# A change to a kernel

A Trainium2 kernel in raw Bass for eight cores. Each change is traced through the code before it is run; then its result is given, and at the end why.

## The inputs

From the reference program:

~~~python
kernel_name = 'mk_seq_postln_d1_jaxref_2048_223c92'
~~~

The reference program's inputs, by name, type and shape, before any split over the cores:

~~~text
L0_attn_x: float32 [4, 4096, 2048]
L0_attn_W_Q: float32 [2048, 1536]
L0_attn_W_K: float32 [2048, 1536]
L0_attn_W_V: float32 [2048, 1536]
L0_attn_W_O: float32 [1536, 2048]
L0_attn_FK0: float32 [1792, 32]
L0_attn_PK0: float32 [4, 8, 64]
L0_attn_FV0: float32 [1792, 32]
L0_attn_PV0: float32 [4, 8, 64]
L0_attn_FK1: float32 [1024, 64]
L0_attn_PK1: float32 [8, 8, 64]
L0_attn_FV1: float32 [1024, 64]
L0_attn_PV1: float32 [8, 8, 64]
L0_ffn_w_gate: float32 [2048, 8192]
L0_ffn_w_up: float32 [2048, 8192]
L0_ffn_w_down: float32 [8192, 2048]
~~~

## The kernel

This version passes the check below. Parts that the changes do not touch are left out, as marked.

~~~python
import numpy as np
import ml_dtypes
from collections import deque
from contextlib import ExitStack
import concourse.bass as bass
import concourse.mybir as mybir
from concourse.bass_utils import run_bass_kernel_spmd
F32 = mybir.dt.float32
BF16 = mybir.dt.bfloat16
U16 = mybir.dt.uint16
AF = mybir.ActivationFunctionType
ALU = mybir.AluOpType
D = 2048
T = 4096
NCK = 16
HPN = 12
FF = 8192
EPS = 1e-5
ORDER_A = (6, 7, 4, 5, 2, 3, 0, 1)
GA = []
for b_, L_ in enumerate(ORDER_A):
    if L_ % 2 == 0:
# ... lines 23 to 25 left out
NA = len(GA)
GA_OF = {g: n for n, g in enumerate(GA)}
UNITS = [(s, hp) for hp in range(6) for s in range(4)] + [(s, hp) for s in range(4) for hp in range(6, 12)]
UNIT_OF = {w: u for u, w in enumerate(UNITS)}
NU = len(UNITS)
FIRST = [0]
for s_, _ in UNITS:
    FIRST.append(FIRST[-1] + 8 * s_ + 5)
NSTEP = FIRST[-1]
STEP_UNIT = [u for u in range(NU) for _ in range(FIRST[u + 1] - FIRST[u])]
NTASK = 30
def task_of(u):
    return UNITS[u][1] if u < 24 else u - 18
def last_unit(a):
    return 4 * a + 3 if a < 6 else a + 18
def pieces(n):
    s = UNITS[STEP_UNIT[n]][0]
    j = n - FIRST[STEP_UNIT[n]]
    if j < 8 * s:
        return ((j, 0, 512, 0),)
    own, oth = 8 * s, 8 * s + 4
    return (((own, 0, 512, 0),), ((oth, 0, 512, 0),),
            ((own + 1, 128, 384, 0), (own + 3, 384, 128, 384)),
            ((oth + 1, 128, 384, 0), (oth + 3, 384, 128, 384)),
            ((own + 2, 256, 256, 0), (oth + 2, 256, 256, 256)))[j - 8 * s]
def diagonal(n):
    d = n - FIRST[STEP_UNIT[n] + 1] + 5
    return d if d >= 0 else None
MASKED = []
for n_ in range(NSTEP):
    MASKED.append((MASKED[-1] if n_ else 0) + (diagonal(n_) is not None))
def wo_in(fm):
    return 2 if fm < 2 else (6 if fm < 8 else HPN)
WO_OFF = [0, 2048, 4096, 5888, 7680, 9472] + [11264 + 1024 * i for i in range(6)]
def wo_col(ho, fm):
    return WO_OFF[ho] + 128 * fm - (0 if ho < 2 else (256 if ho < 6 else 1024))
def n_atoms(item):
    return {"Q": 16, "K": 16, "V": 16, "norm": 2, "wo": 0, "sum": 16, "ssq": 16}[item[0]] + (
        wo_in(item[2]) if item[0] == "wo" else 0)
LEAD = 100.0
def schedule(rate1=3.3, rate2=2.3, bonus=7.0):
# ... lines 67 to 81 left out
    def emit(*w):
        out.append(w)
    def try_obload():
        while obq:
            s = obq[0]
            last = UNIT_OF[(s, 11)] if s < 3 else UNIT_OF[(3, 10)]
            if ("norm", last) not in done or ("V", 7, 7) not in done or (s == 3 and ("wo", 1, 15) not in done):
                return
            obq.popleft()
            emit("obload", s)
            later.append((now[0] + 30, s))
    def finished(it):
        done.add(it)
        kind = it[0]
        if it == ("Q", 6, 5):
            emit("woload", 0)
        if kind in "QKV" and it[2] == (7 if kind == "V" else 5):
# ... lines 99 to 117 left out
        try_obload()
    def output(force=False):
        while later and (force or later[0][0] <= now[0]):
            s = later.popleft()[1]
            base.extend(("wo", s, fm) for fm in range(16 if s < 3 else 8))
            if s < 3:
                base.extend((("sum", s), ("ssq", s)))
    def start():
# ... lines 126 to 129 left out
        else:
            return False
        cur[1] = 0
        items.append(cur[0])
        if cur[0][0] == "sum":
            for fm in range(4):
                emit("sq", cur[0][1], fm)
        return True
    def pump(q):
        while q > 0:
# ... lines 140 to 153 left out
    def until(what):
        while what not in done:
            pump(1.0)
    def late(force=False):
        while apps and (force or apps[0][0] <= now[0]):
            w = apps.popleft()
            emit(*w[1:])
            if w[1:] == ("app", 0, 15):
                emit("xres", 2)
            if w[1:] == ("app", 1, 15):
                emit("xres", 3)
            if w[1:] == ("app", 2, 15):
                emit("x1store", 2)
    def row(force=False):
        while rows and (force or rows[0][0] <= now[0]) and (
                rows[0][1] == 0 or ("norm", rows[0][1] - 1) in done):
            u = rows.popleft()[1]
            emit("rows", u)
            norms.append((now[0] + 2, u))
    def load(a):
        if a >= 6:
            until(("V", 2 * UNITS[a + 18][0] + 1, 7))
        emit("load", a)
    def values(m):
# ... lines 178 to 181 left out
        if m == FIRST[u + 1] - 1:
            if u >= 3:
                while ("norm", u - 3) not in done:
                    row(True)
                    pump(1.0)
            emit("fo", u)
# ... lines 188 to 195 left out
    def mask(m):
        if diagonal(m) is not None:
            emit("mask", m)
    for n in range(0, NSTEP, 2):
# ... lines 200 to 211 left out
        if n:
            values(n - 2)
            values(n - 1)
    late(True)
    mask(NSTEP - 2)
    mask(NSTEP - 1)
    values(NSTEP - 2)
    values(NSTEP - 1)
    while ("wo", 3, 7) not in done:
        now[0] += 1
        row()
        output(True)
        pump(8.0)
        late(True)
    now[0] += 9
    row(True)
    now[0] += 9
    pump(2.0)
# ... lines 230 to 233 left out
    return out, items
SCHED, ITEMS = schedule()
ITEM_OF = {it: i for i, it in enumerate(ITEMS)}
def build_program():
    nc = bass.Bass("TRN2", target_bir_lowering=False)
    st = ExitStack()
    E = st.enter_context
    dt = nc.dram_tensor
    xb = dt("xb", [8, 128, 8192], F32, kind="ExternalInput").ap()
    w1q = dt("w1q", [128, 4608], F32, kind="ExternalInput").ap()
    w1k = dt("w1k", [128, 4608], F32, kind="ExternalInput").ap()
    w1v = dt("w1v", [128, 4608], F32, kind="ExternalInput").ap()
    w2q = dt("w2q", [128, 12288], F32, kind="ExternalInput").ap()
    w2k = dt("w2k", [128, 12288], F32, kind="ExternalInput").ap()
    w2v = dt("w2v", [128, 12288], F32, kind="ExternalInput").ap()
    wf = dt("wf", [128, 1920], F32, kind="ExternalInput").ap()
    pb0 = dt("pb0", [64, 256], F32, kind="ExternalInput").ap()
    pb1 = dt("pb1", [128, 512], F32, kind="ExternalInput").ap()
    wo = dt("wo", [128, 17408], F32, kind="ExternalInput").ap()
    wg = dt("wg", [64, 128, NCK * 128], F32, kind="ExternalInput").ap()
    wu = dt("wu", [64, 128, NCK * 128], F32, kind="ExternalInput").ap()
    wd = dt("wd", [16, 4, 128, 2048], F32, kind="ExternalInput").ap()
    msk = dt("msk", [128, 1536], BF16, kind="ExternalInput").ap()
    outT = dt("outT", [D, 2048], F32, kind="ExternalOutput").ap()
    kspill = dt("kspill", [HPN, 128, T], BF16, kind="Internal").ap()
    vspill = dt("vspill", [HPN, 128, 32 * 130], BF16, kind="Internal").ap()
    qspill = dt("qspill", [HPN, 128, 2048], BF16, kind="Internal").ap()
    ospill = dt("ospill", [4, HPN, 128, 512], BF16, kind="Internal").ap()
    x1spill = dt("x1spill", [128, 16384], BF16, kind="Internal").ap()
    NCOL = 104160
    ar = E(nc.sbuf_tensor("ar", [128, NCOL], BF16))
    def A(off, cols, r0=0, rows=128):
        return ar[r0:r0 + rows, off:off + cols]
    w2v_o, w2k_o, w2q_o = 0, 12288, 24576
    xblk_o, st_o, ST = 36864, 53248, 10304
    psk_o, psv_o, psq_o = 73856, 80000, 86240
    e_o, fo_o, osp_o, sm_o, rowb_o, msk_o = 89312, 94432, 97504, 99552, 101600, 102624
    w1q_o, w1k_o, w1v_o = st_o, st_o + 4608, st_o + 9216
    wf_o, pb0_o, pb1_o, cb_o = st_o + 13824, st_o + 15744, st_o + 16000, st_o + 16512
    wo_o, mom_o, sq_o, tmp1_o = 24576, 41984, 86240, 88288
    PSQ = (psq_o, e_o)
    OB = (0, 73856, 80000, 73856)
    XR = (45056, 16384)
    RC = 16384
    REG = (0, 16384, 32768, 63488, 79872)
    wring_o, NW = 53248, 5
    ab_o, s_o, mn_o = 49152, 96256, 98304
    sm32 = A(sm_o, 2048, rows=1).bitcast(F32)
    rowb = A(rowb_o, 1024, rows=1)
    mean1 = E(nc.sbuf_tensor("mean1", [128, 128], BF16))
    onesr = E(nc.sbuf_tensor("onesr", [1, 128], BF16))
    ps = E(nc.psum_tensor("ps", [128, 4096], F32))
    def bank(b, rows=128, cols=512, coff=0, r0=0):
        return ps[r0:r0 + rows, 512 * b + coff: 512 * b + coff + cols]
    def banks(b, n):
        return ps[:, b * 512:(b + n) * 512]
    S = lambda n: E(nc.semaphore(n))
    d_wq0, d_wq1, d_wf, d_wk, d_wv = S("d_wq0"), S("d_wq1"), S("d_wf"), S("d_wk"), S("d_wv")
    d_wt2, d_mk, d_wo = S("d_wt2"), S("d_mk"), S("d_wo")
    d_xp = [S("d_xp%d" % i) for i in range(3)]
    d_xb = [S("d_xb0"), S("d_xb1")]
    d_ks, d_vs, d_qs = [S("d_ks0"), S("d_ks1")], [S("d_vs0"), S("d_vs1")], [S("d_qs0"), S("d_qs1")]
    d_st = [S("d_st0"), S("d_st1")]
    d_os = [S("d_os%d" % i) for i in range(4)]
    d_ob, d_xr = [S("d_ob%d" % i) for i in range(4)], [S("d_xr0"), S("d_xr1")]
    d_w = [S("d_w%d" % i) for i in range(NW)]
    d_x1s = S("d_x1s")
    d_x1 = [S("d_x1%d" % i) for i in range(4)]
    d_so = [S("d_so0"), S("d_so1")]
    s_init, s_pg, s_ev = S("s_init"), S("s_pg"), S("s_ev")
    s_sc, s_exp, s_msk, s_av = S("s_sc"), S("s_exp"), S("s_msk"), S("s_av")
    s_fo, s_ln, s_rec = S("s_fo"), S("s_ln"), S("s_rec")
    s_sq, s_ssq, s_mm, s_rs, s_t1, s_app = S("s_sq"), S("s_ssq"), S("s_mm"), S("s_rs"), S("s_t1"), S("s_app")
    s_dv, s_pc, s_si, s_h, s_hs = S("s_dv"), S("s_pc"), S("s_si"), S("s_h"), S("s_hs")
    s_r2, s_q2, s_st2, s_mom, s_ml = S("s_r2"), S("s_q2"), S("s_st2"), S("s_mom"), S("s_ml")
    s_t2, s_ap2 = S("s_t2"), S("s_ap2")
    def f32(off, n):
        return A(off, 2 * n).bitcast(F32)
    def xblk(par):
        return A(xblk_o + par * 8192, 8192)
    def eslot(n):
        return A(e_o + (n % 5) * 1024, 1024)
    def fo(u):
        return A(fo_o + (u % 3) * 1024, 1024, rows=65)
    def kslot(a, kt, hd):
        return A(st_o + (a % 2) * ST + kt * 128, 128, r0=64 * hd, rows=64)
    def vslot(a, kt, hd):
        return A(st_o + (a % 2) * ST + 4096 + kt * 130 + 65 * hd, 65)
    def qslot(u, hd):
        a = task_of(u)
        return A(st_o + (a % 2) * ST + 8256 + (512 * UNITS[u][0] if a < 6 else 0), 512, r0=64 * hd, rows=64)
    def psv(slot):
        return A(psv_o + slot * 3120, 3120)
    def c_buf(b, i):
        return A(cb_o + (b % 2) * 1024 + 512 * i, 512, rows=64 if i == 0 else 128)
    def xres(s, fm):
        return A(XR[s % 2] + fm * 512, 512)
    def sqs(s, fm):
        return A(sq_o + (fm % 4) * 512, 512)
    def ev_item(it):
        return NA + ITEM_OF[it] + 1
    def o_count(k, upto):
        return sum(1 for u in range(upto + 1) if u % 4 == k)
    def w1(base, i, kc):
        return A(base + kc * 256 + i * 128, 128) if i < 2 else A(base + 512 + kc * 512 + (i - 2) * 128, 128)
    def pe_first(t):
        for n, (b, kind, i) in enumerate(GA):
            L = ORDER_A[b]
            x_ = xblk(b % 2)
            g = bank(n % 8)
            def xc(kc, c0=0, w=512):
                return x_[:, kc * 512 + c0: kc * 512 + c0 + w]
# ... lines 346 to 349 left out
            if kind == "Q":
# ... lines 351 to 357 left out
                for kc in range(nk):
                    mm = t.matmul(g, w1(w1q_o, i, kc), xc(kc), start=(kc == 0), stop=(kc == nk - 1))
            elif kind == "c":
                if b == 0 and i == 0:
# ... lines 362 to 364 left out
                for kc in range(lo, 16):
                    mm = t.matmul(bank(n % 8, rows=w), A(off + (kc - lo) * w, w), xc(kc),
                                  start=(kc == lo), stop=(kc == 15))
            elif kind == "K":
# ... lines 369 to 371 left out
                for kc in range(nk - 1):
                    t.matmul(g, w1(w1k_o, i, kc), xc(kc), start=(kc == 0), stop=False)
                if i < 2:
                    t.wait_ge(s_ev, GA_OF[(b, "c", 0)] + 1)
                    t.matmul(g, A(pb0_o + i * 128, 128, rows=32), c_buf(b, 0)[0:32, :], start=False, stop=False)
                else:
                    t.wait_ge(s_ev, GA_OF[(b, "c", 1)] + 1)
                    t.matmul(g, A(pb1_o + (i - 2) * 128, 128, rows=64), c_buf(b, 1)[0:64, :],
                             start=False, stop=False)
                mm = t.matmul(g, w1(w1k_o, i, nk - 1), xc(nk - 1), start=False, stop=True)
            else:
                if b == 0 and i == 0:
# ... lines 384 to 386 left out
                off = w1v_o + 512 * half
                g = bank(n % 8, cols=w)
                for kc in range(nk - 1):
                    t.matmul(g, xc(kc, ts * 128, 128), A(off + kc * w, w), start=(kc == 0), stop=False)
                if half == 0:
                    t.matmul(g, c_buf(b, 0)[32:64, ts * 128:(ts + 1) * 128], A(pb0_o, 256, r0=32, rows=32),
                             start=False, stop=False, tile_position=(32, 0))
                else:
                    t.matmul(g, c_buf(b, 1)[64:128, ts * 128:(ts + 1) * 128], A(pb1_o, 512, r0=64, rows=64),
                             start=False, stop=False, tile_position=(64, 0))
                mm = t.matmul(g, xc(nk - 1, ts * 128, 128), A(off + (nk - 1) * w, w), start=False, stop=True)
            mm.then_inc(s_pg, 1)
    def values_out(slot, ts, h0, nh):
        return psv(slot).rearrange("p (h t j x) -> p h t j x", h=6, t=4, j=2)[:, h0:h0 + nh, ts, :, 0:64]
    def values_in(b, nh):
        return bank(b, cols=128 * nh).rearrange("p (h j x) -> p h j x", h=nh, j=2)
    def dve_first(v):
        v.memset(mean1[:, :], 1.0 / 2048)
# ... lines 405 to 407 left out
        for n, (b, kind, i) in enumerate(GA):
            v.wait_ge(s_pg, n + 1)
            if kind == "Q":
                if i == 0 and b >= 4:
                    v.wait_ge(d_qs[b // 2 % 2], 16)
                ev = v.tensor_copy(A(PSQ[b // 2 % 2] + i * 512, 512), bank(n % 8))
            elif kind == "c":
                ev = v.tensor_copy(c_buf(b, i), bank(n % 8, rows=64 if i == 0 else 128))
            elif kind == "K":
                if i == 0 and b >= 2:
                    v.wait_ge(d_ks[b % 2], 16 * (b // 2))
                ev = v.tensor_copy(A(psk_o + (b % 2) * 3072 + i * 512, 512), bank(n % 8))
            else:
                if i == 0 and b >= 2:
                    v.wait_ge(d_vs[b % 2], 16 * (b // 2))
                h0, nh = (0, 2) if i % 2 == 0 else (2, 4)
                ev = v.tensor_copy(values_out(b % 2, i // 2, h0, nh), values_in(n % 8, nh))
            ev.then_inc(s_ev, 1)
    def store_k(sy, slot, L, h0):
        sy.dma_start(out=kspill[h0:h0 + 6, :, L * 512:(L + 1) * 512].rearrange("h p x -> p h x"),
                     in_=A(psk_o + slot * 3072, 3072).rearrange("p (h x) -> p h x", h=6)).then_inc(d_ks[slot], 16)
    def store_v(sy, slot, L, h0):
        sy.dma_start(out=vspill[h0:h0 + 6, :, L * 520:(L + 1) * 520].rearrange("h p x -> p h x"),
                     in_=psv(slot).rearrange("p (h x) -> p h x", h=6)).then_inc(d_vs[slot], 16)
    def store_q(sy, slot, s, h0):
        sy.dma_start(out=qspill[h0:h0 + 6, :, s * 512:(s + 1) * 512].rearrange("h p x -> p h x"),
                     in_=A(PSQ[slot], 3072).rearrange("p (h x) -> p h x", h=6)).then_inc(d_qs[slot], 16)
    def sp_first(sy):
        sy.dma_start(out=A(msk_o, 1536), in_=msk).then_inc(d_mk, 16)
        for b, L in enumerate(ORDER_A):
            if L % 2 == 0:
                sy.wait_ge(s_ev, GA_OF[(b, "Q", 5)] + 1)
                store_q(sy, b // 2 % 2, L // 2, 0)
            sy.wait_ge(s_ev, GA_OF[(b, "K", 5)] + 1)
            store_k(sy, b % 2, L, 0)
            sy.wait_ge(s_ev, GA_OF[(b, "V", 7)] + 1)
            store_v(sy, b % 2, L, 0)
    def pool_first(p):
        def xpart(L, par, c0, c1):
            return p.dma_start(out=xblk(par)[:, c0 * 512:c1 * 512], in_=xb[L, :, c0 * 512:c1 * 512])
        xpart(ORDER_A[0], 0, 0, 2).then_inc(d_xp[0], 16)
        p.dma_start(out=A(w1q_o, 512), in_=w1q[:, 0:512]).then_inc(d_wq0, 16)
        p.dma_start(out=A(w1q_o + 512, 4096), in_=w1q[:, 512:4608]).then_inc(d_wq1, 16)
        xpart(ORDER_A[0], 0, 2, 8).then_inc(d_xp[1], 16)
        xpart(ORDER_A[0], 0, 8, 16).then_inc(d_xp[2], 16)
        p.dma_start(out=A(wf_o, 1920), in_=wf).then_inc(d_wf, 16)
        p.dma_start(out=A(pb0_o, 256, rows=64), in_=pb0).then_inc(d_wf, 16)
        p.dma_start(out=A(pb1_o, 512), in_=pb1).then_inc(d_wf, 16)
        p.dma_start(out=A(w1k_o, 4608), in_=w1k).then_inc(d_wk, 16)
        p.dma_start(out=A(w1v_o, 4608), in_=w1v).then_inc(d_wv, 16)
        for b in range(1, 8):
            if b >= 2:
                p.wait_ge(s_pg, GA_OF[(b - 2, "V", 7)] + 1)
# ... lines 461 to 464 left out
    def pe_attention(t):
        t.wait_ge(s_ev, NA)
        t.wait_ge(d_wt2, 48)
        for what, *k in SCHED:
            if what == "sc":
                pe_scores(t, k[0])
            elif what == "av":
                pe_values(t, k[0])
            elif what == "atom":
                pe_atom(t, k[0], k[1])
    def pe_scores(t, n):
# ... lines 476 to 482 left out
        for pi, (kt, q0, w, c0) in enumerate(ps_):
            for hd in range(2):
                mm = t.matmul(bank(2 * (n % 2) + hd, cols=w, coff=c0), kslot(a, kt, hd),
                              qslot(u, hd)[:, q0:q0 + w], start=True, stop=True, tile_position=(64 * hd, 0))
        mm.then_inc(s_sc, 1)
    def pe_values(t, n):
        u = STEP_UNIT[n]
# ... lines 490 to 495 left out
        for hd in range(2):
            for pi, (kt, q0, w, c0) in enumerate(ps_):
                mm = t.matmul(bank(6 + hd, rows=65, cols=w, coff=q0), vslot(task_of(u), kt, hd),
                              eslot(n)[:, hd * 512 + c0: hd * 512 + c0 + w], start=(n == FIRST[u]),
                              stop=(n == FIRST[u + 1] - 1 and pi == len(ps_) - 1))
        mm.then_inc(s_av, 1)
    def pe_atom(t, gi, j):
        it = ITEMS[gi]
        kind, last = it[0], j == n_atoms(it) - 1
# ... lines 505 to 507 left out
        if kind in "QKV":
# ... lines 509 to 512 left out
            if kind == "V":
                ts, half = divmod(i, 2)
                w = 512 if half == 0 else 256
                mm = t.matmul(bank(b, cols=w), x_[:, j * 512 + ts * 128: j * 512 + (ts + 1) * 128],
                              A(w2v_o + j * 768 + 512 * half, w), start=(j == 0), stop=last)
            else:
                base = w2q_o if kind == "Q" else w2k_o
                mm = t.matmul(bank(b), A(base + j * 768 + i * 128, 128), x_[:, j * 512:(j + 1) * 512],
                              start=(j == 0), stop=last)
        elif kind == "norm":
            if j == 0:
                t.wait_ge(s_rec, it[1] + 1)
            mm = t.matmul(bank(b, rows=64, r0=64 * j), onesr[0:1, 0:64], rowb[0:1, 512 * j:512 * (j + 1)],
                          start=True, stop=True, tile_position=(0, 64 * j))
        elif kind == "wo":
            _, s, fm = it
# ... lines 529 to 531 left out
            if j == 11 and s == 3 and fm == 8:
                t.wait_ge(s_ev, ev_item(("norm", NU - 1)))
            mm = t.matmul(bank(b), A(wo_o + wo_col(j, fm), 128), A(OB[s] + j * 512, 512),
                          start=(j == 0), stop=last)
        elif kind == "sum":
            if j == 0:
                t.wait_ge(s_ev, ev_item(("wo", it[1], 15)))
            mm = t.matmul(bank(b), mean1[:, :], xres(it[1], j), start=(j == 0), stop=last)
        else:
            t.wait_ge(s_sq, 16 * it[1] + j + 1)
            mm = t.matmul(bank(b), mean1[:, :], sqs(it[1], j), start=(j == 0), stop=last)
            if not last:
                mm.then_inc(s_ssq, 1)
        if last:
            mm.then_inc(s_pg, 1)
    def act_attention(a):
        a.wait_ge(d_qs[1], 32)
        for what, *k in SCHED:
            if what == "exp":
                n = k[0]
                a.wait_ge(s_sc, n + 1)
                if n >= 5:
                    a.wait_ge(s_av, n - 4)
                a.activation(eslot(n), banks(2 * (n % 2), 2), AF.Exp, scale=0.125).then_inc(s_exp, 1)
            elif what == "rows":
                u = k[0]
                a.wait_ge(s_fo, u + 1)
                if u > 0:
                    a.wait_ge(s_rec, u)
                a.activation(sm32, A(fo_o + (u % 3) * 1024, 1024, r0=64, rows=1), AF.Ln).then_inc(s_ln, 1)
                a.wait_ge(s_ln, u + 1)
                if u > 0:
                    a.wait_ge(s_pg, ev_item(("norm", u - 1)))
                a.activation(rowb, sm32, AF.Exp, scale=-1.0).then_inc(s_rec, 1)
            elif what == "rstd":
                s = k[0]
                a.wait_ge(s_ev, ev_item(("ssq", s)))
                a.activation(f32(mom_o + 2048, 512), f32(mom_o + 1024, 512), AF.Ln).then_inc(s_rs, 1)
                a.wait_ge(s_rs, 2 * s + 1)
                a.activation(f32(mom_o + 2048, 512), f32(mom_o + 2048, 512), AF.Exp, scale=-0.5).then_inc(s_rs, 1)
    def dve_attention(v):
        v.wait_ge(d_mk, 16)
        for what, *k in SCHED:
            if what == "mask":
                dve_mask(v, k[0])
            elif what == "fo":
                u = k[0]
                v.wait_ge(s_av, FIRST[u + 1])
                if u >= 3:
                    v.wait_ge(s_ln, u - 2)
                    v.wait_ge(s_ev, ev_item(("norm", u - 3)))
                v.tensor_copy(fo(u), ps[0:65, 3072:4096]).then_inc(s_fo, 1)
            elif what == "evict":
                dve_evict(v, k[0])
            elif what == "sq":
                s, fm = k
                n = 16 * s + fm
                v.wait_ge(s_ev, ev_item(("wo", s, fm)))
                if n == 0:
                    v.wait_ge(d_qs[0], 16 * 6)
                if fm >= 4:
                    v.wait_ge(s_ssq, 15 * s + fm - 3)
                v.tensor_tensor(sqs(s, fm), xres(s, fm), xres(s, fm), ALU.mult).then_inc(s_sq, 1)
            elif what == "mr":
                s = k[0]
                v.wait_ge(s_rs, 2 * s + 2)
                v.tensor_tensor(f32(mom_o, 512), f32(mom_o, 512), f32(mom_o + 2048, 512), ALU.mult).then_inc(s_mm, 1)
            elif what == "app":
                dve_app(v, k[0], k[1])
    def dve_mask(v, n):
        d = diagonal(n)
        kind = (0, 1, 0, 1, 2)[d]
        es = eslot(n).rearrange("p (h c x) -> p h c x", h=2, c=4)
        mk = A(msk_o + kind * 512, 512).rearrange("p (h c x) -> p h c x", h=2, c=2)
        v.wait_ge(s_exp, n + 1)
        if d < 2:
            es, mk = es[:, :, 0, :], mk[:, :, 0, :]
        elif d < 4:
            es = es[:, :, 0:4:3, :]
        else:
            es = es[:, :, 0:4:2, :]
        v.tensor_tensor(es, es, mk, ALU.mult).then_inc(s_msk, 1)
    def dve_evict(v, gi):
        it = ITEMS[gi]
        kind, b = it[0], 4 + gi % 2
        v.wait_ge(s_pg, NA + gi + 1)
        if kind == "Q":
            if it[2] == 0:
                v.wait_ge(d_qs[0], 16 * (2 + it[1] // 2))
            ev = v.tensor_copy(A(psq_o + it[2] * 512, 512), bank(b))
        elif kind == "K":
            if it[2] == 0:
                v.wait_ge(d_ks[it[1] % 2], 16 * (4 + it[1] // 2))
            ev = v.tensor_copy(A(psk_o + (it[1] % 2) * 3072 + it[2] * 512, 512), bank(b))
        elif kind == "V":
            if it[2] == 0:
# ... lines 628 to 630 left out
        elif kind == "norm":
# ... lines 632 to 634 left out
            else:
                o = osp_o + (u % 4) * 512
                if u >= 4:
                    v.wait_ge(d_os[u % 4], 16 * (u // 4))
            v.tensor_tensor(A(o, 512, rows=64), fo(u)[0:64, 0:512], bank(b, rows=64), ALU.mult)
            ev = v.tensor_tensor(A(o, 512, r0=64, rows=64), fo(u)[0:64, 512:1024], bank(b, rows=64, r0=64), ALU.mult)
        elif kind == "wo":
            _, s, fm = it
            if fm == 0:
                v.wait_ge(d_xr[s % 2], 16 * (s // 2 + 1))
            ev = v.tensor_tensor(xres(s, fm), bank(b), xres(s, fm), ALU.add)
        elif kind == "sum":
            s = it[1]
            if s > 0:
                v.wait_ge(s_app, 16 * s)
            v.tensor_copy(f32(mom_o, 512), bank(b)).then_inc(s_ev, 1)
            v.wait_ge(s_ev, ev_item(it))
            v.tensor_tensor(f32(mom_o + 1024, 512), f32(mom_o, 512), f32(mom_o, 512), ALU.mult).then_inc(s_mm, 1)
            return
        else:
            v.wait_ge(s_mm, 2 * it[1] + 1)
            ev = v.scalar_tensor_tensor(f32(mom_o + 1024, 512), bank(b), EPS, f32(mom_o + 1024, 512),
                                        ALU.add, ALU.subtract)
        ev.then_inc(s_ev, 1)
    def dve_app(v, s, fm):
        n = 16 * s + fm
        tmp = f32(tmp1_o, 512)
        if fm == 0:
            v.wait_ge(s_mm, 2 * s + 2)
        if n > 0:
            v.wait_ge(s_app, n)
        v.tensor_tensor(tmp, xres(s, fm), f32(mom_o + 2048, 512), ALU.mult).then_inc(s_t1, 1)
        v.wait_ge(s_t1, n + 1)
        dst = A(REG[0] + fm * 1024 + s * 512, 512) if s < 2 else xres(s, fm)
        v.tensor_tensor(dst, tmp, f32(mom_o, 512), ALU.subtract).then_inc(s_app, 1)
    def store_x1(sy, s):
        sy.wait_ge(s_app, 16 * (s + 1))
        sy.dma_start(out=x1spill.rearrange("p (f t) -> p f t", f=16)[:, :, (s - 2) * 512:(s - 1) * 512],
                     in_=A(XR[s % 2], 8192).rearrange("p (f t) -> p f t", f=16)).then_inc(d_x1s, 16)
# ... lines 674 to 714 left out
        sy.dma_start(out=A(o, nt * 128), in_=kspill[hp, :, 0:nt * 128]).then_inc(d_st[a % 2], 16)
        sy.dma_start(out=A(o + 8256, nq), in_=qspill[hp, :, q0:q0 + nq]).then_inc(d_st[a % 2], 16)
        sy.dma_start(out=A(o + 4096, nt * 130), in_=vspill[hp, :, 0:nt * 130]).then_inc(d_st[a % 2], 16)
# ... lines 718 to 732 left out
        sy.dma_start(out=A(OB[s], 512 * nh).rearrange("p (h q) -> p h q", h=nh),
                     in_=ospill[s, 0:nh].rearrange("h p q -> p h q")).then_inc(d_ob[s], 16)
    def pool_attention(p):
# ... lines 736 to 751 left out
        p.wait_ge(s_av, FIRST[last_unit(NTASK - 2) + 1])
    def x1f(blk, fm):
        return A(REG[blk] + fm * 1024, 1024)
    def hslot(blk, k):
        region = ((2, 3, 4, 1), (2, 3, 4, 0))[blk][k // 16]
        return A(REG[region] + (k % 16) * 1024, 1024)
    def wslot(p_):
        return A(wring_o + (p_ % NW) * 2048, 2048)
    def sqb(fm):
        return A(ab_o + (fm % 2) * 1024, 1024)
    def quarters(blk, fm):
        return (3, 0, 1, 2) if blk == 0 and fm == 15 else (0, 1, 2, 3)
    def moments(blk):
        base = REG[4] if blk == 0 else s_o
        return [f32(base + 2048 * i, 1024) for i in range(3)]
    def ostage(blk, fm):
        base = REG[4] + 6144 if blk == 0 else ab_o
        return f32(base + 2048 * (fm % 2), 1024)
    def pe_ffn(t):
        for blk in range(2):
            for k in range(64):
                K, p = 64 * blk + k, 192 * blk + 2 * k
                b = 4 * (k % 2)
                for w in range(2):
                    t.wait_ge(d_w[(p + w) % NW], 16 * ((p + w) // NW + 1))
                    if blk == 1 and k < 2:
                        t.wait_ge(s_r2, 16) if k == 0 else t.wait_ge(s_mom, 3)
                    elif K >= 2:
                        t.wait_ge(s_si if w == 0 else s_h, K - 1)
# ... lines 781 to 786 left out
                    for kc in range(NCK):
                        if blk == 1 and k == 0 and w == 0 and kc % 4 == 0:
                            t.wait_ge(d_x1[kc // 4], 16)
                        for th in range(2):
                            mm = t.matmul(bank(b + 2 * w + th), wslot(p + w)[:, kc * 128:(kc + 1) * 128],
                                          x1f(blk, kc)[:, th * 512:(th + 1) * 512],
                                          start=(kc == 0), stop=(kc == NCK - 1))
                    mm.then_inc(s_pc, 1)
                if blk == 1 and k == 0:
                    pe_stats(t, 0, 15)
            for fm in range(16):
                b = 2 * (fm % 2)
                if fm == 0:
                    t.wait_ge(s_si, 64 * blk + 63)
                elif fm == 1:
                    t.wait_ge(s_h, 64 * blk + 64)
                    t.wait_ge(s_si, 64 * blk + 64)
                else:
                    t.wait_ge(s_r2, 16 * blk + fm - 1)
                for j, q in enumerate(quarters(blk, fm)):
                    p = 192 * blk + 128 + 4 * fm + j
                    t.wait_ge(d_w[p % NW], 16 * (p // NW + 1))
                    for kk in range(16):
                        k = 16 * q + kk
                        if fm == 0 and kk % 4 == 0:
                            t.wait_ge(s_hs, 16 * blk + k // 4 + 1)
                        for th in range(2):
                            mm = t.matmul(bank(b + th), wslot(p)[:, kk * 128:(kk + 1) * 128],
                                          hslot(blk, k)[:, th * 512:(th + 1) * 512],
                                          start=(j == 0 and kk == 0), stop=(j == 3 and kk == 15))
                    mm.then_inc(s_pc, 1)
                if fm > 0:
                    pe_stats(t, blk, fm - 1)
        pe_stats(t, 1, 15)
    def pe_stats(t, blk, fm):
        t.wait_ge(s_q2, 16 * blk + fm + 1)
        sq = sqb(fm)
        for i, src in enumerate((x1f(blk, fm), sq)):
            for th in range(2):
                mm = t.matmul(bank(4 + 2 * i + th), mean1[:, :], src[:, th * 512:(th + 1) * 512],
                              start=(fm == 0), stop=(fm == 15))
        mm.then_inc(s_st2, 1)
    def act_ffn(a):
        for blk in range(2):
            for k in range(64):
                K, p = 64 * blk + k, 192 * blk + 2 * k
                a.wait_ge(s_pc, p + 1)
                if K >= 2:
                    a.wait_ge(s_h, K - 1)
                a.activation(A(s_o + (k % 2) * 1024, 1024), banks(4 * (k % 2), 2),
                             AF.Silu).then_inc(s_si, 1)
                if blk == 1 and k == 0:
                    act_moments(a, 0)
        act_moments(a, 1)
    def act_moments(a, blk):
        m_, v_, r_ = moments(blk)
        a.wait_ge(s_mom, 4 * blk + 3)
        a.activation(r_, v_, AF.Ln).then_inc(s_ml, 1)
        a.wait_ge(s_ml, 2 * blk + 1)
        a.activation(r_, r_, AF.Exp, scale=-0.5).then_inc(s_ml, 1)
    def dve_moments(v, blk):
        m_, v_, r_ = moments(blk)
        v.wait_ge(s_st2, 16 * (blk + 1))
        v.tensor_copy(m_, banks(4, 2)).then_inc(s_mom, 1)
        v.wait_ge(s_mom, 4 * blk + 1)
        v.tensor_tensor(v_, m_, m_, ALU.mult).then_inc(s_mom, 1)
        v.wait_ge(s_mom, 4 * blk + 2)
        v.scalar_tensor_tensor(v_, banks(6, 2), EPS, v_, ALU.add, ALU.subtract).then_inc(s_mom, 1)
        v.wait_ge(s_ml, 2 * blk + 2)
        v.tensor_tensor(m_, m_, r_, ALU.mult).then_inc(s_mom, 1)
        v.wait_ge(s_mom, 4 * blk + 4)
    def dve_apply(v, blk, fm):
        m_, v_, r_ = moments(blk)
        n = 16 * blk + fm
        xf, o = x1f(blk, fm), ostage(blk, fm)
        if n >= 2:
            v.wait_ge(d_so[fm % 2], 16 * (n // 2))
        v.tensor_tensor(o, xf, r_, ALU.mult).then_inc(s_t2, 1)
        v.wait_ge(s_t2, n + 1)
        v.tensor_tensor(o, o, m_, ALU.subtract).then_inc(s_ap2, 1)
    def dve_ffn(v, dv):
        for blk in range(2):
            for k in range(64):
                K, p = 64 * blk + k, 192 * blk + 2 * k
                i = k % 4
                if blk == 1 and k == 0:
                    dve_sums(v, 0, 15)
                if blk == 0 and k < 3:
                    for fm in range(*((0, 8), (8, 12), (12, 16))[k]):
                        dve_app(v, 3, fm)
                if blk == 0 and k == 3:
                    v.wait_ge(s_app, 64)
                    v.wait_ge(d_x1s, 16)
                v.wait_ge(s_si, K + 1)
                v.wait_ge(s_pc, p + 2)
                if blk == 1 and k == 32:
                    v.wait_ge(d_so[0], 128)
                    v.wait_ge(d_so[1], 128)
                if k == 48:
                    v.wait_ge(s_ap2, 16) if blk == 1 else v.wait_ge(d_x1s, 32)
                v.tensor_tensor(hslot(blk, k), banks(4 * (k % 2) + 2, 2), A(s_o + (k % 2) * 1024, 1024),
                                ALU.mult).then_inc(s_h, 1)
                if blk == 1 and k == 0:
                    dve_moments(v, 0)
                if blk == 1 and 2 <= k < 18:
                    dve_apply(v, 0, k - 2)
                if i < 3:
                    continue
# ... lines 895 to 906 left out
                    v.tensor_tensor(o, x, y, op).then_inc(s_dv, 1)
                    dv += 1
                v.wait_ge(s_dv, dv - 2)
                v.tensor_tensor(m1, m1, m2, ALU.min).then_inc(s_dv, 1)
                v.wait_ge(s_dv, dv)
                v.tensor_tensor(n1, n1, n2, ALU.max).then_inc(s_dv, 1)
                dv += 2
                v.wait_ge(s_dv, dv)
                v.tensor_tensor(m1, m1, n1, ALU.max).then_inc(s_dv, 1)
                dv += 1
                v.wait_ge(s_dv, dv)
                for j in range(4):
                    v.tensor_tensor(ab[j], ab[j], m1, ALU.is_ge).then_inc(s_dv, 1)
                    dv += 1
                for j in range(4):
                    v.wait_ge(s_dv, dv - 3 + j)
                    mul = v.tensor_tensor(h[j], ab[j], h[j], ALU.mult)
                mul.then_inc(s_hs, 1)
            for fm in range(16):
                v.wait_ge(s_pc, 192 * blk + 128 + 4 * (fm + 1))
                v.tensor_tensor(x1f(blk, fm), banks(2 * (fm % 2), 2), x1f(blk, fm), ALU.add).then_inc(s_r2, 1)
                if blk == 1 or fm < 15:
                    dve_sums(v, blk, fm)
        dve_moments(v, 1)
        for fm in range(16):
            dve_apply(v, 1, fm)
    def dve_sums(v, blk, fm):
        n = 16 * blk + fm
        v.wait_ge(s_r2, n + 1)
        if n >= 2:
            v.wait_ge(s_st2, n - 1)
        if fm == 0:
            v.wait_ge(s_hs, 16 * (blk + 1))
        v.tensor_tensor(sqb(fm), x1f(blk, fm), x1f(blk, fm), ALU.mult).then_inc(s_q2, 1)
    def sp_ffn(sy):
        store_x1(sy, 3)
        sy.wait_ge(d_x1s, 32)
        sy.wait_ge(s_pc, 192 - 3)
        for i in range(4):
            sy.dma_start(out=A(REG[1] + i * 4096, 4096), in_=x1spill[:, i * 4096:(i + 1) * 4096]).then_inc(d_x1[i], 16)
        for blk in range(2):
            for fm in range(16):
                sy.wait_ge(s_ap2, 16 * blk + fm + 1)
                sy.dma_start(out=outT[fm * 128:(fm + 1) * 128, blk * 1024:(blk + 1) * 1024],
                             in_=ostage(blk, fm)).then_inc(d_so[fm % 2], 16)
        sy.wait_ge(d_so[0], 16 * 16)
        sy.wait_ge(d_so[1], 16 * 16)
    def pool_ffn(g):
        for blk in range(2):
            for j in range(192):
                p = 192 * blk + j
                if j < 128:
                    src = (wg, wu)[j % 2][j // 2]
                else:
                    fm, q = divmod(j - 128, 4)
                    src = wd[fm, quarters(blk, fm)[q]]
                if p >= NW:
                    g.wait_ge(s_pc, p - NW + 1)
                g.dma_start(out=wslot(p), in_=src).then_inc(d_w[p % NW], 16)
    with nc.Block() as block:
        @block.tensor
        def _(t):
            pe_first(t)
            pe_attention(t)
            pe_ffn(t)
        @block.vector
        def _(v):
            dve_first(v)
            dve_attention(v)
            dve_ffn(v, 0)
        @block.scalar
        def _(a):
            act_attention(a)
            act_ffn(a)
        @block.sync
        def _(sy):
            sp_first(sy)
            sp_attention(sy)
            sp_ffn(sy)
        @block.gpsimd
        def _(p):
            pool_first(p)
            pool_attention(p)
            pool_ffn(p)
    return nc, st
_PERM = None
def _perm():
    global _PERM
    if _PERM is None:
        p = np.arange(FF)
        _PERM = 4 * (p % 2048) + (p // 2048)
    return _PERM
def _wtiles(w):
    r = w.reshape(NCK, 128, 64, 128).transpose(2, 1, 0, 3).reshape(64, 128, NCK * 128)
    return np.ascontiguousarray(r[_fill()])
def _fill():
    k = np.arange(64)
    return k // 4 + 16 * (k % 4)
def _wdown(w):
    r = w.reshape(64, 128, 16, 128)[_fill()].reshape(4, 16, 128, 16, 128)
    return np.ascontiguousarray(r.transpose(3, 0, 2, 1, 4).reshape(16, 4, 128, 2048))
def _blockdiag(P):
    nh, r, dk = P.shape
    out = np.zeros((nh * r, nh * dk), np.float32)
    for h in range(nh):
        out[h * r:(h + 1) * r, h * dk:(h + 1) * dk] = P[h]
    return out
def _masks(parity):
    tri = (np.arange(128)[:, None] <= np.arange(128)[None, :]).astype(np.float32)
    oth = np.full((128, 128), float(parity), np.float32)
    out = np.zeros((128, 3, 2, 2, 128), np.float32)
    for kind, (m0, m1) in enumerate(((tri, tri), (oth, oth), (tri, oth))):
        out[:, kind, :, 0] = m0[:, None]
        out[:, kind, :, 1] = m1[:, None]
    return out.reshape(128, 1536).astype(ml_dtypes.bfloat16)
def _chunks(w):
    c = w.shape[0] // 128
    return w.reshape(c, 128, -1).transpose(1, 0, 2).reshape(128, -1)
def _tier01(w):
    return np.ascontiguousarray(np.concatenate([_chunks(w[:256, :256]), _chunks(w[:1024, 256:768])], 1))
def _tier2(w):
    return np.ascontiguousarray(_chunks(w[:, 768:]))
def _tiles(parity):
    out = []
    for g in range(4):
        own = [2 * (4 * g + i) + parity for i in range(4)]
        out += own + [2 * (4 * g + i) + 1 - parity for i in range(4)]
    return out
_CACHE = {}
def prep_inputs(L0_attn_x, L0_attn_W_Q, L0_attn_W_K, L0_attn_W_V, L0_attn_W_O,
                L0_attn_FK0, L0_attn_PK0, L0_attn_FV0, L0_attn_PV0,
                L0_attn_FK1, L0_attn_PK1, L0_attn_FV1, L0_attn_PV1,
                L0_ffn_w_gate, L0_ffn_w_up, L0_ffn_w_down):
    n = lambda a: np.asarray(a, np.float32)
    x = n(L0_attn_x)
    perm = _perm()
    wf = np.concatenate([_chunks(np.concatenate([n(L0_attn_FK0), n(L0_attn_FV0)], 1)),
                         _chunks(np.concatenate([n(L0_attn_FK1), n(L0_attn_FV1)], 1))], 1)
    w = n(L0_attn_W_O)
    wo = np.concatenate([w[128 * h:128 * (h + 1), (0 if h < 2 else (256 if h < 6 else 1024)):]
                         for h in range(HPN)], 1)
    shared = dict(
        w1q=_tier01(n(L0_attn_W_Q)), w1k=_tier01(n(L0_attn_W_K)), w1v=_tier01(n(L0_attn_W_V)),
        w2q=_tier2(n(L0_attn_W_Q)), w2k=_tier2(n(L0_attn_W_K)), w2v=_tier2(n(L0_attn_W_V)),
        wf=np.ascontiguousarray(wf),
        pb0=np.concatenate([_blockdiag(n(L0_attn_PK0)), _blockdiag(n(L0_attn_PV0))], 0),
        pb1=np.concatenate([_blockdiag(n(L0_attn_PK1)), _blockdiag(n(L0_attn_PV1))], 0),
        wo=np.ascontiguousarray(wo),
        wg=_wtiles(n(L0_ffn_w_gate)[:, perm]),
        wu=_wtiles(n(L0_ffn_w_up)[:, perm]),
        wd=_wdown(n(L0_ffn_w_down)[perm, :]),
    )
    in_maps = []
    for c in range(8):
        b, par = c // 2, c % 2
        xt = x[b].reshape(32, 128, D)[_tiles(par)].reshape(8, 512, NCK, 128)
        in_maps.append(dict(shared, xb=np.ascontiguousarray(xt.transpose(0, 3, 2, 1)).reshape(8, 128, 8192),
                            msk=_masks(par)))
    return in_maps
def kernel(**inputs):
    in_maps = prep_inputs(**inputs)
    if "nc" not in _CACHE:
        nc, st = build_program()
        _CACHE["nc"] = nc
        _CACHE["st"] = st
    res = run_bass_kernel_spmd(_CACHE["nc"], in_maps, core_ids=list(range(8)))
    return assemble(res.results)
def assemble(results):
    out = np.empty((4, 32, 128, D), np.float32)
    for c in range(8):
        o = np.asarray(results[c]["outT"])
        out[c // 2, c % 2::2] = o.T.reshape(16, 128, D)
    return out.reshape(4, T, D)
~~~

## The check

Each version is built for the chip and then run in the instruction-level simulator with its race detector on. The run must end, and the outputs must be finite and agree with the reference within bounds. A version can fail by a data race, a semaphore race, a deadlock, NaN or inf, wrong values, a read of memory that it has not written, or a refusal by the build. The simulator fills memory that was never written with NaN and refuses most reads of bytes that still belong to an earlier tile.

## Change 1, to the kernel above

~~~diff
--- before.py
+++ after.py
@@ -254,6 +254,7 @@
     wu = dt("wu", [64, 128, NCK * 128], F32, kind="ExternalInput").ap()
     wd = dt("wd", [16, 4, 128, 2048], F32, kind="ExternalInput").ap()
     msk = dt("msk", [128, 1536], BF16, kind="ExternalInput").ap()
+    eyes = dt("eyes", [128, 256], BF16, kind="ExternalInput").ap()
     outT = dt("outT", [D, 2048], F32, kind="ExternalOutput").ap()
     kspill = dt("kspill", [HPN, 128, T], BF16, kind="Internal").ap()
     vspill = dt("vspill", [HPN, 128, 32 * 130], BF16, kind="Internal").ap()
@@ -282,6 +283,7 @@
     rowb = A(rowb_o, 1024, rows=1)
     mean1 = E(nc.sbuf_tensor("mean1", [128, 128], BF16))
     onesr = E(nc.sbuf_tensor("onesr", [1, 128], BF16))
+    eye = E(nc.sbuf_tensor("eye", [128, 256], BF16))
     ps = E(nc.psum_tensor("ps", [128, 4096], F32))
     def bank(b, rows=128, cols=512, coff=0, r0=0):
         return ps[r0:r0 + rows, 512 * b + coff: 512 * b + coff + cols]
@@ -300,13 +302,14 @@
     d_x1s = S("d_x1s")
     d_x1 = [S("d_x1%d" % i) for i in range(4)]
     d_so = [S("d_so0"), S("d_so1")]
+    d_sl = [S("d_sl%d" % i) for i in range(4)]
     s_init, s_pg, s_ev = S("s_init"), S("s_pg"), S("s_ev")
     s_sc, s_exp, s_msk, s_av = S("s_sc"), S("s_exp"), S("s_msk"), S("s_av")
     s_fo, s_ln, s_rec = S("s_fo"), S("s_ln"), S("s_rec")
     s_sq, s_ssq, s_mm, s_rs, s_t1, s_app = S("s_sq"), S("s_ssq"), S("s_mm"), S("s_rs"), S("s_t1"), S("s_app")
     s_dv, s_pc, s_si, s_h, s_hs = S("s_dv"), S("s_pc"), S("s_si"), S("s_h"), S("s_hs")
     s_r2, s_q2, s_st2, s_mom, s_ml = S("s_r2"), S("s_q2"), S("s_st2"), S("s_mom"), S("s_ml")
-    s_t2, s_ap2 = S("s_t2"), S("s_ap2")
+    s_t2, s_ap2, s_hl, s_xm = S("s_t2"), S("s_ap2"), S("s_hl"), S("s_xm")
     def f32(off, n):
         return A(off, 2 * n).bitcast(F32)
     def xblk(par):
@@ -434,6 +437,7 @@
                      in_=A(PSQ[slot], 3072).rearrange("p (h x) -> p h x", h=6)).then_inc(d_qs[slot], 16)
     def sp_first(sy):
         sy.dma_start(out=A(msk_o, 1536), in_=msk).then_inc(d_mk, 16)
+        sy.dma_start(out=eye[:, :], in_=eyes).then_inc(d_mk, 16)
         for b, L in enumerate(ORDER_A):
             if L % 2 == 0:
                 sy.wait_ge(s_ev, GA_OF[(b, "Q", 5)] + 1)
@@ -570,7 +574,7 @@
                 a.wait_ge(s_rs, 2 * s + 1)
                 a.activation(f32(mom_o + 2048, 512), f32(mom_o + 2048, 512), AF.Exp, scale=-0.5).then_inc(s_rs, 1)
     def dve_attention(v):
-        v.wait_ge(d_mk, 16)
+        v.wait_ge(d_mk, 32)
         for what, *k in SCHED:
             if what == "mask":
                 dve_mask(v, k[0])
@@ -818,6 +822,7 @@
                 if fm > 0:
                     pe_stats(t, blk, fm - 1)
         pe_stats(t, 1, 15)
+        pe_last(t)
     def pe_stats(t, blk, fm):
         t.wait_ge(s_q2, 16 * blk + fm + 1)
         sq = sqb(fm)
@@ -837,7 +842,7 @@
                              AF.Silu).then_inc(s_si, 1)
                 if blk == 1 and k == 0:
                     act_moments(a, 0)
-        act_moments(a, 1)
+        act_moments_last(a)
     def act_moments(a, blk):
         m_, v_, r_ = moments(blk)
         a.wait_ge(s_mom, 4 * blk + 3)
@@ -855,6 +860,48 @@
         v.wait_ge(s_ml, 2 * blk + 2)
         v.tensor_tensor(m_, m_, r_, ALU.mult).then_inc(s_mom, 1)
         v.wait_ge(s_mom, 4 * blk + 4)
+    def olast(fm):
+        return f32(REG[4] + 2048 * (fm % 4), 1024)
+    def mean_part(i):
+        return A(REG[3] + 1024 * i, 1024)
+    LASTB = (0, 2, 6, 4)
+    def pe_last(t):
+        for fm in range(16):
+            b = LASTB[fm % 4]
+            if fm == 0:
+                t.wait_ge(s_hl, 2)
+            if fm == 2:
+                t.wait_ge(s_mom, 5)
+            if fm >= 4:
+                t.wait_ge(s_ap2, 16 + fm - 3)
+            for th in range(2):
+                cols = slice(th * 512, (th + 1) * 512)
+                t.matmul(bank(b + th), eye[:, 0:128], x1f(1, fm)[:, cols], start=True, stop=False)
+                t.matmul(bank(b + th), eye[:, 128:256], mean_part(0)[:, cols], start=False, stop=False)
+                mm = t.matmul(bank(b + th), eye[:, 128:256], mean_part(1)[:, cols], start=False, stop=True)
+            mm.then_inc(s_xm, 1)
+    def act_moments_last(a):
+        m_, v_, r_ = moments(1)
+        a.wait_ge(s_st2, 32)
+        a.activation(v_, banks(4, 2), AF.Square).then_inc(s_ml, 1)
+        a.wait_ge(s_mom, 5)
+        a.activation(r_, v_, AF.Ln).then_inc(s_ml, 1)
+        a.wait_ge(s_ml, 4)
+        a.activation(r_, r_, AF.Exp, scale=-0.5).then_inc(s_ml, 1)
+    def dve_last(v):
+        m_, v_, r_ = moments(1)
+        v.wait_ge(s_st2, 32)
+        v.tensor_copy(mean_part(0), banks(4, 2)).then_inc(s_hl, 1)
+        v.wait_ge(s_ml, 3)
+        v.scalar_tensor_tensor(v_, banks(6, 2), EPS, v_, ALU.add, ALU.subtract).then_inc(s_mom, 1)
+        v.wait_ge(s_hl, 1)
+        v.tensor_tensor(mean_part(1), banks(4, 2), mean_part(0), ALU.subtract).then_inc(s_hl, 1)
+        v.wait_ge(s_ml, 5)
+        for fm in range(16):
+            if fm >= 4:
+                v.wait_ge(d_sl[fm % 4], 16 * (fm // 4))
+            v.wait_ge(s_xm, fm + 1)
+            v.tensor_tensor(olast(fm), banks(LASTB[fm % 4], 2), r_, ALU.mult).then_inc(s_ap2, 1)
     def dve_apply(v, blk, fm):
         m_, v_, r_ = moments(blk)
         n = 16 * blk + fm
@@ -927,9 +974,7 @@
                 v.tensor_tensor(x1f(blk, fm), banks(2 * (fm % 2), 2), x1f(blk, fm), ALU.add).then_inc(s_r2, 1)
                 if blk == 1 or fm < 15:
                     dve_sums(v, blk, fm)
-        dve_moments(v, 1)
-        for fm in range(16):
-            dve_apply(v, 1, fm)
+        dve_last(v)
     def dve_sums(v, blk, fm):
         n = 16 * blk + fm
         v.wait_ge(s_r2, n + 1)
@@ -944,13 +989,16 @@
         sy.wait_ge(s_pc, 192 - 3)
         for i in range(4):
             sy.dma_start(out=A(REG[1] + i * 4096, 4096), in_=x1spill[:, i * 4096:(i + 1) * 4096]).then_inc(d_x1[i], 16)
-        for blk in range(2):
-            for fm in range(16):
-                sy.wait_ge(s_ap2, 16 * blk + fm + 1)
-                sy.dma_start(out=outT[fm * 128:(fm + 1) * 128, blk * 1024:(blk + 1) * 1024],
-                             in_=ostage(blk, fm)).then_inc(d_so[fm % 2], 16)
-        sy.wait_ge(d_so[0], 16 * 16)
-        sy.wait_ge(d_so[1], 16 * 16)
+        for fm in range(16):
+            sy.wait_ge(s_ap2, fm + 1)
+            sy.dma_start(out=outT[fm * 128:(fm + 1) * 128, 0:1024], in_=ostage(0, fm)).then_inc(d_so[fm % 2], 16)
+        for fm in range(16):
+            sy.wait_ge(s_ap2, 16 + fm + 1)
+            sy.dma_start(out=outT[fm * 128:(fm + 1) * 128, 1024:2048], in_=olast(fm)).then_inc(d_sl[fm % 4], 16)
+        for i in range(2):
+            sy.wait_ge(d_so[i], 16 * 8)
+        for i in range(4):
+            sy.wait_ge(d_sl[i], 16 * 4)
     def pool_ffn(g):
         for blk in range(2):
             for j in range(192):
@@ -1045,7 +1093,9 @@
     w = n(L0_attn_W_O)
     wo = np.concatenate([w[128 * h:128 * (h + 1), (0 if h < 2 else (256 if h < 6 else 1024)):]
                          for h in range(HPN)], 1)
+    eyes = np.concatenate([np.eye(128), np.full((128, 128), -1 / 128)], 1)
     shared = dict(
+        eyes=eyes.astype(ml_dtypes.bfloat16),
         w1q=_tier01(n(L0_attn_W_Q)), w1k=_tier01(n(L0_attn_W_K)), w1v=_tier01(n(L0_attn_W_V)),
         w2q=_tier2(n(L0_attn_W_Q)), w2k=_tier2(n(L0_attn_W_K)), w2v=_tier2(n(L0_attn_W_V)),
         wf=np.ascontiguousarray(wf),
~~~

### Trace

1. The hunks in order.
   - DRAM input `eyes` [128, 256] BF16.
   - SBUF tensor `eye` [128, 256] BF16.
   - Semaphores `d_sl[0..3]`, `s_hl`, `s_xm`.
   - `sp_first` adds a DMA into `eye` on `d_mk`; the wait in `dve_attention` rises from 16 to 32.
   - `pe_ffn` ends with `pe_last`: matmuls into banks 0-7.
   - `act_ffn` ends with `act_moments_last`: Square from banks 4-5, then Ln and Exp.
   - New helpers: `olast` at REG[4], `mean_part` at REG[3], `LASTB`, `dve_last`.
   - `dve_ffn` calls `dve_last` in place of `dve_moments(v, 1)` and sixteen `dve_apply`.
   - `sp_ffn` splits the stores: `ostage(0, fm)` on `d_so`, `olast` on `d_sl`.
   - The host builds the identity beside a block of -1/128.

2. Does the space hold? `ar` takes 104160 * 2 = 208320 bytes per partition, `mean1` and `onesr` 256 each, `eye` 512. The total is 209344. The Trainium skill's SBUF page gives about 208 KiB usable, so about 3,500 bytes remain. Named semaphores rise by six to 77, below the 256 on the core, of which some are reserved.

3. Is `eye` written before PE reads it? Both DMAs count on `d_mk`, and `v.wait_ge(d_mk, 32)` needs both in full. PE's first read follows `t.wait_ge(s_hl, 2)`, incremented by DVE long after that wait. The host array has the declared shape and dtype. Closed.

4. Semaphore bases on entry to the tail. `dve_moments(v, 0)` leaves `s_mom` at 4; `act_moments(a, 0)` leaves `s_ml` at 2; sixteen `dve_apply(v, 0, ..)` leave `s_ap2` at 16; the last `pe_stats` takes `s_st2` to 32. Then Square makes `s_ml` 3, scalar_tensor_tensor makes `s_mom` 5, Ln 4, Exp 5. The waits `s_ml` 3, `s_mom` 5, `s_ml` 4 and `s_ml` 5 match in that order, with no cycle: Square needs only `s_st2`, and DVE's second instruction needs Square. Each of these semaphores has one incrementing engine.

5. SBUF overlap of the new buffers.
   - `mean_part` covers columns 63488 to 65536, which are `hslot(1, 16)` and `hslot(1, 17)`. Their PE reads precede the last `pe_stats`, and `v.wait_ge(s_st2, 32)` follows it. The weight ring ends at 53248 + 10240 = 63488, so it does not touch them.
   - `v_` of `moments(1)` is 98304 to 100352, at `mn_o`. ACT now writes it first. `s_st2` 32 follows `s_q2` 32, which DVE issues after its min/max work; the uses of `mn_o` are in partly left-out lines, but they precede that point on DVE.
   - `olast` covers 79872 to 88064, over `hslot(1, 32..39)` and the even `ostage(0, ..)` at 86016. PE's reads are done, and `v.wait_ge(d_so[0], 128)` at blk 1, k 32 drained the eight even stores.

6. `pe_last` bank reuse by hand.
   - fm 0 and 1 use banks 0-3, whose residual adds finished before DVE raised `s_hl` to 2.
   - fm 2 uses banks 6-7 after `s_mom` 5, the scalar_tensor_tensor that read them.
   - fm 3 uses banks 4-5. DVE's subtract is covered by `s_hl` 2, and Square by DVE's `s_ml` 3 wait before that subtract.
   - fm 4 waits `s_ap2` 17, which is `olast(0)` leaving bank 0. fm 15 waits 28, which is fm 11 leaving banks 4-5.
   
   Each group starts with `start=True` and stops before the next in that bank. No PE write meets a reader.

7. Values. Every column of `mean1` is 1/2048, so all 128 partitions of banks 4-5 hold the same mean. The -1/128 block sums 128 equal rows to minus the high part, then minus the low part. With the identity term, PSUM holds x minus mean, and DVE multiplies by `r_`. The low part is the mean minus its BF16 rounding, so precision is kept. The operands are legal: each DVE instruction has one PSUM input, and Square reads two banks as Silu does.

8. Stores. `olast` slot fm % 4 at fm 4 waits `d_sl[0]` 16, and at fm 15 waits `d_sl[3]` 48. Each semaphore has one store in flight at a time, since the next apply waits for the last. The end waits are 64 on each `d_sl` and 128 on each `d_so`, equal to four and eight stores. Closed.

9. Who reads banks 4-5 first, and when? ACT: `a.wait_ge(s_st2, 32)` then `a.activation(v_, banks(4, 2), AF.Square)`. DVE: `v.wait_ge(s_st2, 32)` then `v.tensor_copy(mean_part(0), banks(4, 2))`. Both are released by the same increment. Does anything order them? DVE's `s_ml` 3 wait stands after the copy, so it orders only the later scalar_tensor_tensor and subtract. ACT does not wait on `s_hl` at all. So nothing stands between the two reads.

10. Are two reads harmless? The bytes do not change, so an ordinary memory race rule would let them pass. The Trainium skill's PSUM page says otherwise for banks: two different engines on one bank and quadrant at once raise PSUM_COLLISION, reads against reads included, and ScalarE read with VectorE read was measured to do so. Both instructions cover all 128 partitions and the same 1024 columns, from the same start, so they overlap in time. The removed `dve_moments(v, 1)` kept every read of banks 4-7 on DVE, so the conflict is new.

11. Is a similar pair elsewhere in the tail? ACT's Ln and Exp touch only `v_` and `r_` in SBUF. DVE's scalar_tensor_tensor on banks 6-7 and its subtract on 4-5 come after `s_ml` 3, so ACT has left PSUM. PE against DVE is covered in step 6. Step 9 is the only unordered pair.

12. Weighing: counts, space, slots and arithmetic close. The remaining fault is the unordered ACT Square and DVE copy on banks 4-5, present on every schedule because one increment releases both. The doubt is whether the detector counts two reads of one bank; the chip's rule does. The forecast is a PSUM bank conflict reported as a race.

Verdict before the run: it fails with a data race (chance of passing: 35 in 100).

### Result

The version failed with a data race.

~~~text
PsumBankConflict: PSUM bank conflict (core 0): DVE READ(ps) and the earlier Activation READ(ps) both use PSUM bank 4, partitions 0-31, and nothing orders them: the earlier instruction is Activation instruction #1051 and engine DVE is only synchronized with Activation instructions through #1050.
Prior Instruction I-30522 : ACT Activation out=[dt.float32@ar_set+49152:[[52080, 128], [1, 1024]]] in=[dt.float32@ps_set+2048:[[4096, 128], [1, 1024]], 0, 1, 0] func=ActivationFunctionType.Square  update:S[s_ml]++1
Current Instruction I-27337 : DVE TensorCopy out=[dt.bfloat16@ar_set+63488:[[104160, 128], [1, 1024]]] in=[dt.float32@ps_set+2048:[[4096, 128], [1, 1024]]]  update:S[s_hl]++1
~~~

## Trying a fix

Step 9 found it. The message's Activation #1051 (I-30522) is the `AF.Square` line and DVE's I-27337 the copy into `mean_part(0)`; bank 4, partitions 0-31, is the first shared piece. ACT must wait for `s_hl` 1, a count the copy already gives.

~~~diff
--- before.py
+++ after.py
@@ -884,4 +884,5 @@
         m_, v_, r_ = moments(1)
         a.wait_ge(s_st2, 32)
+        a.wait_ge(s_hl, 1)
         a.activation(v_, banks(4, 2), AF.Square).then_inc(s_ml, 1)
         a.wait_ge(s_mom, 5)
~~~

The copy finishes before Square starts, and DVE's existing `s_ml` 3 wait keeps its next PSUM reads behind Square. The copy needs nothing from ACT, so no cycle forms. The second `s_hl` increment follows Square and therefore the new wait. No count or space total moves. The remaining risk is a later fault in `pe_last` or the values that the stop at this message hid; steps 6 and 7 argue against one. Chance of passing: 90 in 100.

The patched version passed the check.

The pass confirms that one added wait is enough order for the simulator; the patched version was not run on a chip. The patch cures the fault: the copy finishes before the Square starts. It gives up only the overlap of these two reads, which the bank rule forbids, and keeps the whole change. Placing the DVE copy after its `v.wait_ge(s_ml, 3)` would be another place to mend.

## Why change 1 failed

The rule that decides the case stands in the message and on the Trainium skill's PSUM page: two engines on one bank and quadrant need an order, reads against reads included. Before the change, `dve_moments(v, 1)` kept the tail's reads of banks 4-7 all on DVE.

A chip would likely be harmed too: that page reports wrong data for most colliding readers. No chip run is shown.

The trace in hindsight. Step 9 decided it, and step 10 supplied the read-against-read rule; both hold. Recounted: 209344 bytes used with about 3,500 left, 77 semaphores, `s_ml` 3, 4, 5, `s_mom` 5, waits of 17 and 28 on `s_ap2`, and 64 and 128 on the stores all hold. Step 12's doubt, whether the detector counts two reads of one bank, is settled: it does. Step 5 leaned in part on left-out lines for earlier uses of `mn_o`; the patched version leaves that code as it was and passes in the simulator. The pass shows no second fault.

To carry over. When a change gives one engine an access, even a read, to a PSUM bank and quadrant that another engine also uses, check that semaphore waits order the two accesses; a shared wait on the producing matmul orders neither against the other.
